# A change to a kernel

A Trainium2 kernel in raw Bass. Each change is traced through the code before it is run; then its result is given, and at the end why.

## The inputs

The reference program's inputs, by name, type and shape:

~~~text
x: float32 [64, 64, 1024]
itok_B_78_3631: int32 [64]
itok_B_0_7: int32 [64]
itok_B_2182_4065: int32 [64]
_lenS: int32 [64]
L0_cond_log_dt: float32 [64]
L0_cond_C: float32 [64, 64, 2]
L0_cond_log_A_real: float32 [64, 64]
L0_cond_A_imag: float32 [64, 64]
L0_cond_D: float32 [64]
L1_cond_W_sess: float32 [8, 64, 128]
L1_cond_b_sess: float32 [8, 128]
L1_cond_W2: float32 [128, 64]
L1_cond_b2: float32 [64]
~~~

## The kernel

This version passes the check below. Parts that the changes do not touch are left out, as marked.

~~~python
import math
from contextlib import ExitStack
import concourse.bass as bass
from concourse import mybir
F32 = mybir.dt.float32
F32R = mybir.dt.float32r
I32 = mybir.dt.int32
F16 = mybir.dt.float16
ALU = mybir.AluOpType
ACT = mybir.ActivationFunctionType
B, C, T = 64, 64, 1024
N = 64
HID, SESS = 128, 8
P = 128
HALF = T // 2
CH = T // P
DUOS = CH // 2
SPLIT = CH - 3
RAD = 32
KPAD = T + P
QUAD = 4
ROUNDS = C // QUAD
AHEAD = 2
GROUP = 8
BODIES = C // GROUP
PAIRS = C // 2
PG = GROUP // 2
STEPS = 2 * PAIRS
LEAD = 3
EARLY = C - 16
XRING = 6
DIRECT = C - 4
ZRING = 4
MAGIC = 1.5 * 2.0 ** 23
TURN = 6.283185
INV_TURN = 1.0 / (2.0 * math.pi)
LN2_HI = 0.693359375
LN2_LO = math.log(2.0) - LN2_HI
def need(eng, sem, value):
    if isinstance(value, int) and value <= 0:
        return
    eng.wait_ge(sem, value)
def build_program(nc, x, len1, sid, len2, chans, log_dt, cc, log_a, a_imag, dskip, w_sess, b_sess, w2, b2, out):
    kr = nc.dram_tensor("kr", (C, KPAD), F32, kind="Internal").ap()
    xcd = nc.dram_tensor("xcd", (B, C, T), F32, kind="Internal").ap()
    xc_rows = xcd.rearrange("b c t -> (b c) t")
    out_rows = out.rearrange("b c t -> (b c) t")
    toeplitz = bass.AP(kr.tensor, 0, [[KPAD, C], [1, P], [1, T]])
    def chunk_rows(rows, q, h, g):
        view = bass.AP(rows.tensor, 0, [[2 * T, PAIRS], [T, 2], [P, 2], [C * T, B], [2 * P, DUOS], [1, P]])
        return view[bass.ds(q, 1), h, g ^ h].rearrange("q b m t -> (q b) m t")
    ctx = ExitStack()
    with ctx:
        def sb(name, shape, dt=F32):
            return ctx.enter_context(nc.sbuf_tensor(name, shape, dt))
        def sem(name):
            return ctx.enter_context(nc.semaphore(name))
        ident = sb("ident", [P, P])
        row_t = sb("row_t", [P, T], F16)
        len1_i = sb("len1_i", [P, 1], I32)
        limit = sb("limit", [P, 2])
        sids = sb("sids", [1, B], I32)
        cols = sb("cols", [P, PAIRS, 4])
        w2_s = sb("w2_s", [HID, C])
        b2_col = sb("b2_col", [P, 1])
        ones = sb("ones", [P, P])
        duo_i = sb("duo_i", [P, DUOS, P], I32)
        chan_i = sb("chan_i", [P, 1], I32)
        chan_of = sb("chan_of", [P, 1])
        ints = sb("ints", [P, 3, B], I32)
        ints_f = sb("ints_f", [P, 3, B])
        sess_i = sb("sess_i", [SESS, 1], I32)
        sess_of = sb("sess_of", [SESS, 1])
        onehot = sb("onehot", [SESS, B])
        bs = sb("bs", [SESS, HID])
        la = sb("la", [C, N])
        ai = sb("ai", [C, N])
        ccs = sb("ccs", [C, N, 2])
        ld = sb("ld", [C, 1])
        power = sb("power", [C, 1], I32)
        tiny = sb("tiny", [C, 4])
        dt_c = sb("dt_c", [C, 1])
        small = sb("small", [C, 18, N])
        stack = sb("stack", [C, 4, P])
        zrow = sb("zrow", [C, P])
        exps_i = sb("exps_i", [P, 2, RAD], I32)
        exps = sb("exps", [P, 2, RAD])
        par = sb("par", [P, 4, C])
        phase = sb("phase", [P, 4])
        mag = sb("mag", [P, 2, C, RAD])
# ... lines 91 to 98 left out
        xin = sb("xin", [P, XRING, 2, DUOS, P])
        keep = sb("keep", [P, 2, DUOS * P], I32)
        unit = sb("unit", [P, 1])
        wf = sb("wf", [P, GROUP, T])
        wh = sb("wh", [P, 4, T], F32R)
        wl = sb("wl", [P, 4, T], F32R)
        xh = sb("xh", [P, 2, 2, CH * B], F32R)
        xl = sb("xl", [P, 2, 2, CH * B], F32R)
        xf = sb("xf", [P, 2, 2, CH * B])
        xc = sb("xc", [P, PG, T])
        hid = wf[:, 4:8].rearrange("p k (b t) -> p k b t", b=2)
        tmask = sb("tmask", [P, 2, HALF], F16)
        z = sb("z", [P, ZRING, T])
        wb = sb("wb", [P, PAIRS, HID])
        ws = sb("ws", [P, SESS, HID])
        row_i = xc[:, PG - 1, :].bitcast(I32)
        ps_t = ctx.enter_context(nc.psum_tensor("ps_t", [P, 2, 512], F32))
        ps_y = ctx.enter_context(nc.psum_tensor("ps_y", [P, 4, 512], F32))
        ps_k = ctx.enter_context(nc.psum_tensor("ps_k", [P, 2, 512], F32))
        ps_o = ps_t
        ps_row = ps_k
        ps_h = ps_y[:].rearrange("p (s b) t -> p s b t", b=2)
        in_ld = sem("in_ld")
        in_la = sem("in_la")
        in_ai = sem("in_ai")
        in_len1 = sem("in_len1")
        in_ints = sem("in_ints")
        in_sids = sem("in_sids")
# ... lines 127 to 147 left out
        k_done = sem("k_done")
        krow_done = sem("krow_done")
# ... lines 150 to 154 left out
        tables_done = sem("tables_done")
# ... lines 156 to 167 left out
        conv_done = sem("conv_done")
        y_done = sem("y_done")
        unit_done = sem("unit_done")
        d_ready = sem("d_ready")
        y_stored = [sem(f"y_stored{n}") for n in range(XRING)]
        direct_rows = [sem(f"direct_rows{n}") for n in range(2)]
        xc_loaded = [sem(f"xc_loaded{n}") for n in range(PG)]
        in_ws = sem("in_ws")
        wb_masked = sem("wb_masked")
        row_done = sem("row_done")
        mm1_done = sem("mm1_done")
        hid_done = sem("hid_done")
        mm2_done = sem("mm2_done")
        tmask_done = sem("tmask_done")
        z_done = sem("z_done")
        out_done = sem("out_done")
        last_out = sem("last_out")
        stored = [sem(f"stored{n}") for n in range(ZRING)]
        xc_pairs = xc_rows.rearrange("(q b c) t -> b c q t", b=2, c=C)
        def load_rows(queue, b, channels, done):
            queue.dma_start(xc[b * C + channels.start:b * C + channels.stop, 0:2, :], xc_pairs[b, channels, 0:2, :]
                            ).then_inc(done, 16)
        def store_part(queue, q, h, g):
            queue.dma_start(chunk_rows(xcd, q, h, g), xin[g * B:(g + 1) * B, q % XRING, h]
                            ).then_inc(y_stored[q % XRING], 16)
        def move_part(queue, c, g, n):
            h = c % 2
            to = xc[c:c + C + 1:C, n, :].rearrange("b (m v t) -> b m v t", v=2, t=P)[:, :, g ^ h, :]
            queue.dma_start(to, xin[g * B + 2 * n:g * B + 2 * n + 2, (c // 2) % XRING, h]
                            ).then_inc(direct_rows[n], 16)
        def finish_last(queue, g):
            for h in range(2):
                queue.wait_ge(y_done, C - 1 + h)
                move_part(queue, C - 2 + h, g, 0)
                if h == 0:
                    move_part(queue, C - 2 + h, g, 1)
                store_part(queue, PAIRS - 1, h, g)
                if h == 1:
                    move_part(queue, C - 2 + h, g, 1)
        def stores_of(n, pairs):
            return 64 * len(range(n, pairs, XRING))
        block = ctx.enter_context(nc.Block())
        def bodies_of(body):
            for i in range(BODIES):
                body(i)
        def blocks(w, n, odd):
            own = w[:, n, :].rearrange("p (m v t) -> p m v t", v=2, t=P)
            return own[:, :, 1, :] if odd else own[:, 1:, 0, :]
        def krows(j):
            return j if j <= AHEAD else AHEAD + (j - AHEAD) * QUAD
        def makes(i):
            return not isinstance(i, int) or i < BODIES - 1
        def pair_exists(i, k):
            return not isinstance(i, int) or PG * i + k < PAIRS
        def decays_left(i):
            return not isinstance(i, int) or i + 2 < BODIES
        MAKER = 5
        def angles(eng, own_engine, j):
            TT, TS = own_engine.tensor_tensor, own_engine.tensor_scalar
            own = par[:, 0, bass.ds(j * QUAD, QUAD)]
            need(eng, e_done, j * 1)
            TT(turns[:], own.unsqueeze(1).unsqueeze(3).to_broadcast([P, 2, QUAD, RAD]),
               exps[:].unsqueeze(2).to_broadcast([P, 2, QUAD, RAD]), ALU.mult).then_inc(maker, 1)
            eng.wait_ge(maker, j * MAKER + 1)
            TS(nearest[:, 0:2], turns[:], phase[:, 0:1], MAGIC, ALU.add, ALU.add).then_inc(maker, 1)
            TS(nearest[:, 2], turns[:, 1], phase[:, 1:2], MAGIC, ALU.add, ALU.add).then_inc(maker, 1)
        def decay_arguments(own_engine, own, done):
            own_engine.tensor_tensor(
                mag[:, :, own, :], par[:, 1, own].unsqueeze(1).unsqueeze(3).to_broadcast([P, 2, GROUP, RAD]),
                exps[:].unsqueeze(2).to_broadcast([P, 2, GROUP, RAD]), ALU.mult).then_inc(done, 1)
        @block.sync
        def _(sp):
            sp.dma_start(ld[:], log_dt.rearrange("(h a) -> h a", a=1)).then_inc(in_ld, 16)
            sp.dma_start(la[:], log_a).then_inc(in_la, 16)
            def load_w(i, k):
                if k % 2 == 0:
                    sp.wait_ge(k_stored, i * 32 + (16 * (k // 2) + 16))
                src = toeplitz[bass.ds(i * GROUP + 2 * k, 2)].rearrange("h s c -> s h c")
                sp.dma_start(wf[:, 2 * (k % PG):2 * (k % PG) + 2, :], src).then_inc(w_loaded[k % PG], 16)
            def store_kernels(j):
                sp.wait_ge(krow_done, krows(j + 1))
                sp.dma_start(kr[bass.ds(j * QUAD, QUAD), 0:T].rearrange("h (a b) -> h a b", b=RAD),
                             krow[:]).then_inc(k_stored, 16)
            def store_y(i, k):
                for h in range(2):
                    sp.wait_ge(y_done, i * GROUP + (2 * k + h + 1))
                    for g in range(2):
                        store_part(sp, i * PG + k, h, g)
            def load_first_x(k):
                for h in range(2):
                    for g in range(2):
                        sp.dma_start(xin[g * B:(g + 1) * B, k, h], chunk_rows(x, k, h, g)).then_inc(x_loaded[k], 16)
# ... lines 260 to 271 left out
            sp.wait_ge(k_stored, 16)
            sp.dma_start(wf[:, 0, :], toeplitz[0]).then_inc(w_first, 16)
            sp.dma_start(wf[:, 1, :], toeplitz[1]).then_inc(w_loaded[0], 16)
            load_w(0, 1)
            store_kernels(1)
            load_w(0, 2)
            def load_tables():
                for n, v in enumerate((len2, chans, sid)):
                    sp.dma_start(ints[:, n, :], bass.AP(v.tensor, 0, [[0, P], [1, B]])).then_inc(in_ints, 16)
                sp.dma_start(sids[:], sid.rearrange("(a b) -> a b", a=1)).then_inc(in_sids, 16)
                sp.dma_start(bs[:], b_sess).then_inc(in_late, 16)
                sp.dma_start(w2_s[:], w2).then_inc(in_late, 16)
                for b in range(2):
                    sp.dma_start(ws[b * C:(b + 1) * C], w_sess.rearrange("s c n -> c s n")).then_inc(in_ws, 16)
                sp.dma_start(b2_col[:], bass.AP(b2.tensor, 0, [[0, 2], [1, C], [1, 1]])).then_inc(in_late, 16)
            def body1(i):
                for k in range(PG):
# ... lines 289 to 296 left out
                    if isinstance(i, int) and i == BODIES - 1 and k == 1:
                        sp.wait_ge(tables_done, 1)
                        for n in range(XRING):
                            sp.wait_ge(y_stored[n], stores_of(n, EARLY // 2))
                        load_rows(sp, 0, slice(0, EARLY), early_rows)
            bodies_of(body1)
            store_y(BODIES - 1, PG - 2)
            finish_last(sp, 0)
            for n in range(XRING):
                sp.wait_ge(y_stored[n], stores_of(n, PAIRS))
            def load_pair(q):
                need(sp, out_done, 2 * (q - PG) + 2)
                sp.dma_start(xc[:, q % PG, :], xc_rows[q * P:(q + 1) * P, :]).then_inc(xc_loaded[q % PG], 16)
            def store_pair(q):
                sp.wait_ge(out_done, 2 * q + 2)
                sp.dma_start(out_rows[q * P:(q + 1) * P, :], z[:, q % ZRING, :]).then_inc(stored[q % ZRING], 16)
            for q in range(2, PG):
                load_pair(q)
            for q in range(PAIRS):
                if q + PG < PAIRS:
                    load_pair(q + PG)
                if q + 1 < PAIRS:
                    store_pair(q)
            for n in range(2):
                sp.wait_ge(out_done if n == 0 else last_out, STEPS - 1 if n == 0 else 1)
                half = slice(n * HALF, (n + 1) * HALF)
                sp.dma_start(out_rows[(PAIRS - 1) * P:PAIRS * P, half], z[:, (PAIRS - 1) % ZRING, half]
                             ).then_inc(stored[(PAIRS - 1) % ZRING], 16)
            for n in range(ZRING):
                sp.wait_ge(stored[n], 16 * (PAIRS // ZRING + (n == (PAIRS - 1) % ZRING)))
        @block.gpsimd
        def _(pool):
            nc.gpsimd.memset(dplace[:], 0.0)
            nc.gpsimd.memset(zrow[:], 0.0).then_inc(d_zero, 1)
            nc.gpsimd.memset(ones[:], 1.0).then_inc(ident_done, 1)
            pool.wait_ge(ident_done, 1)
            nc.gpsimd.affine_select(out=ident[:], in_=ones[:], compare_op=ALU.is_equal, fill=0.0, base=0,
                                    pattern=[[-1, P]], channel_multiplier=1).then_inc(ident_done, 1)
            nc.gpsimd.iota(exps_i[:, 0, :], pattern=[[-1, RAD]], base=RAD - 1, channel_multiplier=0).then_inc(iota_done, 1)
            nc.gpsimd.iota(exps_i[:, 1, :], pattern=[[-RAD, RAD]], base=RAD * (RAD - 1),
                           channel_multiplier=0).then_inc(iota_done, 1)
            nc.gpsimd.iota(duo_i[:], pattern=[[2 * P, DUOS], [1, P]], base=0, channel_multiplier=0).then_inc(iota_done, 1)
            nc.gpsimd.iota(row_i, pattern=[[1, T]], base=0, channel_multiplier=0).then_inc(iota_done, 1)
            for n in range(2):
                pool.wait_ge(iota_done, 4 + n)
                nc.gpsimd.iota(chan_i[n * C:(n + 1) * C, :], pattern=[[0, 1]], base=0,
                               channel_multiplier=1).then_inc(iota_done, 1)
            pool.wait_ge(iota_done, 6)
            nc.gpsimd.iota(sess_i[:], pattern=[[0, 1]], base=0, channel_multiplier=1).then_inc(iota_done, 1)
            pool.wait_ge(iota_done, 2)
            nc.gpsimd.tensor_copy(exps[:], exps_i[:]).then_inc(exps_done, 1)
            s = [small[:, n, :] for n in range(18)]
            c_re, c_im = ccs[:, :, 0], ccs[:, :, 1]
            pool.wait_ge(in_ai, 32)
            pool.wait_ge(abs_done, 1)
            for n, one, two in ((11, s[0], s[0]), (12, ai[:], ai[:]), (13, c_re, s[0]), (14, c_im, ai[:]),
                                (15, c_re, ai[:]), (16, c_im, s[0])):
                nc.gpsimd.tensor_tensor(s[n], one, two, ALU.mult).then_inc(coef_done, 1)
            pool.wait_ge(coef_done, 6)
            nc.gpsimd.tensor_tensor(s[11], s[11], s[12], ALU.add).then_inc(coef_done, 1)
            nc.gpsimd.tensor_tensor(s[14], s[14], s[13], ALU.subtract).then_inc(coef_done, 1)
            nc.gpsimd.tensor_tensor(s[15], s[15], s[16], ALU.add).then_inc(coef_done, 1)
            pool.wait_ge(exps_done, 1)
            pool.wait_ge(par_done, 1)
            pool.wait_ge(chain, 1)
            angles(pool, nc.gpsimd, 0)
            pool.wait_ge(in_d, 64)
            pool.wait_ge(unit_done, 1)
            nc.gpsimd.tensor_scalar(dplace[:, :, RAD - 1], dplace[:, :, RAD - 1], unit[:], None, ALU.add
                                    ).then_inc(d_ready, 1)
            pool.wait_ge(krow_done, 1)
            decay_arguments(nc.gpsimd, slice(GROUP, 2 * GROUP), mag_arg[1])
            def pick_weights(i, k):
                pair = bass.ds(i * PG + k, 1)
                for b in range(2):
                    own = slice(b * C, (b + 1) * C)
                    own_sid = pool.value_load(sids[0:1, bass.ds(i * GROUP + (2 * k + b), 1)], min_val=0, max_val=SESS - 1)
                    nc.gpsimd.tensor_tensor(wb[own, pair, :], ws[own, bass.ds(own_sid, 1), :],
                                            cols[own, pair, 2:3].to_broadcast([C, 1, HID]), ALU.mult
                                            ).then_inc(wb_masked, 1)
                    pool.wait_ge(wb_masked, i * GROUP + (2 * k + b + 1))
            def body1(i):
                for k in range(PG):
                    pool.wait_ge(y_done, i * GROUP + (2 * k + 1))
                    if k == 0 and decays_left(i):
                        decay_arguments(nc.gpsimd, bass.ds(i * GROUP + 2 * GROUP, GROUP), mag_arg[1])
                    if i == 1 and k == 0:
                        pool.wait_ge(tables_done, 1)
                        pool.wait_ge(in_sids, 16)
                        pool.wait_ge(in_ws, 32)
                    if i == BODIES - 1:
                        for n in range(2 * k, 2 * k + 2):
                            pick_weights(i - 1 + n // PG, n % PG)
                    elif i > 0:
                        pick_weights(i - 1, k)
            bodies_of(body1)
            for k in range(STEPS - 1):
                pool.wait_ge(z_done, k + 1)
                m, half = k // 2, slice((k % 2) * HALF, (k % 2 + 1) * HALF)
                nc.gpsimd.tensor_tensor(z[:, m % ZRING, half], z[:, m % ZRING, half], xc[:, m % PG, half], ALU.add
                                        ).then_inc(out_done, 1)
        @block.scalar
        def _(act):
            def load_x(i, k):
                slot = (i * PG + k) % XRING
                need(act, y_stored[slot], 64 * ((i * PG + k) // XRING))
                for h in range(2):
                    for g in range(2):
                        act.dma_start(xin[g * B:(g + 1) * B, slot, h], chunk_rows(x, i * PG + k, h, g)
                                     ).then_inc(x_loaded[slot], 16)
            act.dma_start(ai[:], a_imag).then_inc(in_ai, 16)
            act.dma_start(ccs[:], cc).then_inc(in_ai, 16)
            act.wait_ge(in_la, 16)
            nc.scalar.activation(small[:, 0, :], la[:], ACT.Exp).then_inc(abs_done, 1)
            load_x(0, 2)
            act.wait_ge(red_half, 1)
            nc.scalar.activation(small[:, 5, :], small[:, 1, :], ACT.Tanh, scale=0.5).then_inc(sin_half, 1)
            nc.scalar.activation(small[:, 6:8, :], small[:, 3:5, :], ACT.Sin, scale=TURN).then_inc(sin_half, 1)
            def waves(j):
                act.wait_ge(wave_arg, j * 2 + 1)
                nc.scalar.activation(wave[:, 0:2], wave[:, 0:2], ACT.Sin, scale=-TURN, bias=phase[:, 2:3]
                                     ).then_inc(wave_done, 1)
                act.wait_ge(wave_arg, j * 2 + 2)
                nc.scalar.activation(wave[:, 2], wave[:, 2], ACT.Sin, scale=-TURN, bias=phase[:, 3:4]
                                     ).then_inc(wave_done, 1)
            def decays(own, arg, count):
                act.wait_ge(arg, count)
                nc.scalar.activation(mag[:, :, own, :], mag[:, :, own, :], ACT.Exp).then_inc(mag_done, 1)
            def split_x(i, k):
                act.wait_ge(xt_done, i * PG + (k + 1))
                need(act, conv_done, i * GROUP + (2 * k - 2))
                nc.scalar.copy(xf[:, k % 2], ps_t[:])
                nc.scalar.copy(xh[:, k % 2], ps_t[:]).then_inc(xh_done, 1)
            decays(slice(0, GROUP), mag_arg[0], 1)
            waves(0)
# ... lines 432 to 434 left out
            def split_w(i, k):
                act.wait_ge(w_loaded[(k // 2) % PG], i * 16 + (16 * (k // GROUP) + 16))
                need(act, conv_done, i * GROUP + (k // 2 * 2 - 2))
                nc.scalar.copy(wh[:, k % 4, P:], wf[:, k % GROUP, P:]).then_inc(wh_done, 1)
            act.wait_ge(w_first, 16)
            nc.scalar.copy(blocks(wh, 0, True), blocks(wf, 0, True)).then_inc(wh_odd, 1)
            nc.scalar.copy(blocks(wh, 0, False), blocks(wf, 0, False)).then_inc(wh_done, 1)
            act.wait_ge(xt_done, 2)
            nc.scalar.copy(xf[:, 1], ps_t[:])
            split_w(0, 1)
            nc.scalar.copy(xh[:, 1], ps_t[:]).then_inc(xh_done, 1)
            def body1(i):
                for k in range(PG):
# ... lines 448 to 458 left out
                    if isinstance(i, int) and i == BODIES - 1 and k == 1:
                        act.wait_ge(tables_done, 1)
                        for n in range(XRING):
                            act.wait_ge(y_stored[n], stores_of(n, EARLY // 2))
                        load_rows(act, 1, slice(0, EARLY), early_rows)
                    if k == 2 and decays_left(i):
                        decays(bass.ds(i * GROUP + 2 * GROUP, GROUP), mag_arg[1], i + 2)
            bodies_of(body1)
            act.wait_ge(k_done, ROUNDS)
            act.wait_ge(krow_done, krows(ROUNDS))
            act.wait_ge(tables_done, 1)
            nc.scalar.copy(ps_row[:], row_t[:].rearrange("p (n t) -> p n t", n=2)).then_inc(row_done, 1)
            nc.scalar.activation(gelu_first[:], cols[:, 0, 0:1], ACT.Gelu)
            for c in range(DIRECT, C - 2):
                act.wait_ge(y_done, c + 1)
                for n in range(2):
                    for g in range(2):
                        move_part(act, c, g, n)
            for n in range(XRING):
                act.wait_ge(y_stored[n], stores_of(n, DIRECT // 2))
            for b in range(2):
                load_rows(act, b, slice(EARLY, DIRECT), late_rows)
            finish_last(act, 1)
            for k in range(STEPS):
                act.wait_ge(mm1_done, k + 1)
                need(act, mm2_done, k - 3)
                for b in range(2):
                    nc.scalar.activation(hid[:, k % 4, b, :], ps_h[:, k % 2, b, :], ACT.Gelu,
                                         bias=cols[:, k // 2, b:b + 1]).then_inc(hid_done, 1)
        @block.vector
        def _(dve):
            steps = [0]
            def link(ins):
                steps[0] += 1
                ins.then_inc(chain, 1)
                dve.wait_ge(chain, steps[0])
# ... lines 495 to 503 left out
            TT, TS, STT = nc.vector.tensor_tensor, nc.vector.tensor_scalar, nc.vector.scalar_tensor_tensor
            def reduce(j):
                dve.wait_ge(maker, j * MAKER + 2)
                STT(wave[:, 0:2], nearest[:, 0:2], MAGIC, turns[:], ALU.subtract, ALU.subtract).then_inc(wave_arg, 1)
                dve.wait_ge(maker, j * MAKER + 3)
                STT(wave[:, 2], nearest[:, 2], MAGIC, turns[:, 1], ALU.subtract, ALU.subtract).then_inc(wave_arg, 1)
            dve.wait_ge(ident_done, 2)
            nc.vector.tensor_reduce(unit[:], ident[:, RAD - 1::RAD], mybir.AxisListType.X, ALU.add).then_inc(unit_done, 1)
            whole, rem, poly = tiny[:, 0:1], tiny[:, 1:2], tiny[:, 2:3]
            dve.wait_ge(in_ld, 16)
# ... lines 514 to 569 left out
            def factors(j):
                hs = bass.ds(j * QUAD, QUAD)
                dve.wait_ge(wave_done, j * 2 + 2)
                need(dve, k_done, j * 1)
                for n in (1, 2):
                    TT(wave[:, n], wave[:, n], par[:, n + 1, hs].unsqueeze(2).to_broadcast([P, QUAD, RAD]), ALU.mult
                       ).then_inc(maker, 1)
                TT(e1[:], wave[:, 0], mag[:, 0, hs, :], ALU.mult)
                dve.wait_ge(maker, j * MAKER + 5)
                TT(wave[:, 1], wave[:, 1], wave[:, 2], ALU.add).then_inc(sum_done, 1)
                dve.wait_ge(sum_done, j + 1)
                TT(e2[:], wave[:, 1], mag[:, 1, hs, :], ALU.mult).then_inc(e_done, 1)
            def finish_kernels(j):
                dve.wait_ge(k_done, j + 1)
                need(dve, k_stored, j * 16)
                if j < AHEAD:
                    TT(krow[:], ps_k[:, 0, 0:RAD], dplace[:, j, :], ALU.add).then_inc(krow_done, 1)
                    return
                for q in range(QUAD):
                    own = slice(q * RAD, (q + 1) * RAD)
                    TT(krow[own, :], ps_k[own, 0, own], dplace[own, j, :], ALU.add).then_inc(krow_done, 1)
            def split_x(i, k):
                dve.wait_ge(xh_done, i * PG + (k + 1))
                nc.vector.tensor_tensor(xl[:, k % 2], ps_t[:], xh[:, k % 2], ALU.subtract).then_inc(xl_done, 1)
# ... lines 594 to 608 left out
            def keep_masks():
                dve.wait_ge(limit_done, 4)
                for n in range(2):
                    TS(keep[:, n], duo_i[:].rearrange("p m t -> p (m t)"), limit[:, n:n + 1], None, ALU.is_lt
                       ).then_inc(limit_done, 1)
# ... lines 614 to 627 left out
            def split_w(i, k):
                dve.wait_ge(wh_done, i * GROUP + (k + 1))
                nc.vector.tensor_tensor(wl[:, k % 4, P:], wf[:, k % GROUP, P:], wh[:, k % 4, P:],
                                        ALU.subtract).then_inc(wl_done, 1)
            def keep_y(i, k):
                nc.vector.copy_predicated(
                    xin[:, (i * PG + k // 2) % XRING, k % 2].rearrange("p m t -> p (m t)"), keep[:, k % 2],
                    ps_y[:, k % 4, ::-1]).then_inc(y_done, 1)
            def keep_pair(i, k):
                for h in range(2):
                    dve.wait_ge(conv_done, i * GROUP + (2 * k + h + 1))
                    keep_y(i, 2 * k + h)
            dve.wait_ge(wh_odd, 1)
            TT(blocks(wl, 0, True), blocks(wf, 0, True), blocks(wh, 0, True), ALU.subtract).then_inc(wl_odd, 1)
            dve.wait_ge(wh_done, 1)
            TT(blocks(wl, 0, False), blocks(wf, 0, False), blocks(wh, 0, False), ALU.subtract).then_inc(wl_done, 1)
            split_w(0, 1)
            split_x(0, 1)
            dve.wait_ge(limit_done, 6)
            def body1(i):
                for k in range(PG):
# ... lines 649 to 669 left out
                    if i == 1 and k == 2:
                        dve.wait_ge(bias_mm, 1)
                        nc.vector.tensor_copy(cols[:, :, 0:2], ps_k[:, 1, 0:B].rearrange("p (q b) -> p q b", b=2)
                                              ).then_inc(tables_done, 1)
            bodies_of(body1)
            dve.wait_ge(in_late, 48)
            dve.wait_ge(tables_done, 1)
            dve.wait_ge(row_done, 1)
            def time_mask(k):
                need(dve, z_done, k - 1)
                nc.vector.tensor_scalar(tmask[:, k % 2, :], ps_row[:, k % 2, :], cols[:, k // 2, 3:4], None, ALU.is_lt
                                        ).then_inc(tmask_done, 1)
            time_mask(0)
            for k in range(STEPS):
                m, half = (k // 2) % ZRING, slice((k % 2) * HALF, (k % 2 + 1) * HALF)
                if k + 1 < STEPS:
                    time_mask(k + 1)
                dve.wait_ge(mm2_done, k + 1)
                dve.wait_ge(tmask_done, k + 1)
                if k % 2 == 0:
                    need(dve, stored[m], 16 * (k // (2 * ZRING)))
                nc.vector.scalar_tensor_tensor(z[:, m, half], ps_o[:, k % 2, :], b2_col[:], tmask[:, k % 2, :],
                                               ALU.add, ALU.mult).then_inc(z_done, 1)
            dve.wait_ge(z_done, STEPS)
            last = (PAIRS - 1) % ZRING
            TT(z[:, last, HALF:], z[:, last, HALF:], xc[:, PG - 1, HALF:], ALU.add).then_inc(last_out, 1)
        @block.tensor
        def _(pe):
            def transpose_x(i, k):
                need(pe, xl_done, i * PG + k)
                slot = (i * PG + k) % XRING
                pe.wait_ge(x_loaded[slot], 64 * ((i * PG + k) // XRING) + 64)
                for h in range(2):
                    for m in range(DUOS):
                        to = m if h == 0 else DUOS - 1 - m
                        last = nc.tensor.transpose(ps_t[:, h, to * P:(to + 1) * P], xin[:, slot, h, m, :], ident[:])
                last.then_inc(xt_done, 1)
            def kernels(j):
                pe.wait_ge(e_done, j + 1)
                need(pe, krow_done, krows(j))
                if j >= AHEAD:
                    nc.tensor.matmul(ps_k[:, 0, 0:QUAD * RAD], e2[:].rearrange("p q a -> p (q a)"),
                                     e1[:].rearrange("p q b -> p (q b)"), start=True, stop=True).then_inc(k_done, 1)
                    return
                for q in range(QUAD):
                    last = nc.tensor.matmul(ps_k[RAD * q:RAD * (q + 1), 0, 0:RAD], e2[:, q, :], e1[:, q, :],
                                            start=True, stop=True)
                last.then_inc(k_done, 1)
            pe.wait_ge(ident_done, 2)
            for n in range(2):
                pe.wait_ge(stack_done, 2 * n + 2)
                if n == 1:
                    pe.wait_ge(par_done, 1)
                for q in (2 * n, 2 * n + 1):
                    last = nc.tensor.transpose(ps_k[:, 1, q * C:(q + 1) * C], stack[:, q, :], ident[0:C, 0:C])
                last.then_inc(par_t, 1)
                if n == 0:
                    transpose_x(0, 0)
# ... lines 728 to 731 left out
            def conv(i, k):
                xs = k % 2
                pe.wait_ge(xl_done, i * PG + (k + 1))
                need(pe, y_done, i * GROUP + (2 * k - 2))
                def lags(w, n, c, duos):
                    own = w[:, n, :].rearrange("p (m v t) -> p m v t", v=2, t=P)
                    return own[:, (c + 1) // 2:(c + 1) // 2 + duos, (c + 1) % 2, :]
                def duo_product(h, c):
                    duos = (CH - c) // 2
                    dst = ps_y[:, 2 * (k % 2) + h, 0:duos * P].rearrange("p (m t) -> p m t", t=P)
                    cols = slice(c * B, (c + 2) * B) if h == 0 else slice((CH - 2 - c) * B, (CH - c) * B)
                    if c >= SPLIT:
                        return nc.tensor.matmul(dst, xf[:, xs, h, cols], lags(wf, 2 * k + h, c, duos),
                                                start=False, stop=(c == CH - 2))
                    for t, (w, v) in enumerate(((wh, xh), (wl, xh), (wh, xl))):
                        last = nc.tensor.matmul(dst, v[:, xs, h, cols], lags(w, (2 * k + h) % 4, c, duos),
                                                start=(c == 0 and t == 0), stop=False)
                    return last
                if i + k == 0:
                    pe.wait_ge(wl_odd, 1)
                    for c in (0, 2, 4):
                        duo_product(0, c)
                pe.wait_ge(wl_done, i * GROUP + (2 * k + 1))
                for c in (1, 3) if i + k == 0 else range(SPLIT):
                    duo_product(0, c)
                if i == 0 and k == 1:
                    kernels(AHEAD)
                pe.wait_ge(wl_done, i * GROUP + (2 * k + 2))
                duo_product(1, 0)
                for h in range(2):
# ... lines 762 to 765 left out
                for c in range(SPLIT, CH - 1):
                    last = duo_product(0, c)
                last.then_inc(conv_done, 1)
                for c in range(1, CH - 1):
                    last = duo_product(1, c)
                last.then_inc(conv_done, 1)
            def body1(i):
                for k in range(PG):
                    if pair_exists(i, k + 1) and not (isinstance(i, int) and i == 0 and k == 0):
                        transpose_x(i, k + 1)
                    if k % 2 == 1 and makes(i) and i + k > 1:
                        kernels(i * 2 + (k // 2 + AHEAD))
                    conv(i, k)
                    if i == 1 and k == 1:
                        pe.wait_ge(onehot_done, 1)
                        pe.wait_ge(in_late, 48)
                        nc.tensor.matmul(ps_k[:, 1, 0:B], bs[:], onehot[:], start=True, stop=True).then_inc(bias_mm, 1)
            bodies_of(body1)
            pe.wait_ge(xl_done, PAIRS)
            for _ in range(3):
                nc.tensor.matmul(ps_o[:, 0, :], ident[:], xf[:, 0, 0, :], start=True, stop=True)
            pe.wait_ge(y_done, C)
            pe.wait_ge(wb_masked, (BODIES - 1) * GROUP)
            def hidden(k):
                q, half = k // 2, slice((k % 2) * HALF, (k % 2 + 1) * HALF)
                need(pe, hid_done, 2 * (k - 2) + 2)
                if k % 2 == 0 and q == PAIRS - PG:
                    pe.wait_ge(wb_masked, B)
                if k == 0:
                    pe.wait_ge(early_rows, 32)
                    pe.wait_ge(late_rows, 32)
                    pe.wait_ge(direct_rows[0], 128)
                elif k == 2:
                    pe.wait_ge(direct_rows[1], 128)
                elif k % 2 == 0 and q > 1:
                    pe.wait_ge(xc_loaded[q % PG], 16 * (q // PG + (q % PG > 1)))
                for b in range(2):
                    own = slice(b * C, (b + 1) * C)
                    last = nc.tensor.matmul(ps_h[:, k % 2, b, :], wb[own, q, :], xc[own, q % PG, half],
                                            start=True, stop=True)
                last.then_inc(mm1_done, 1)
            def outputs(k):
                pe.wait_ge(hid_done, 2 * k + 2)
                need(pe, z_done, k - 1)
                for b in range(2):
                    last = nc.tensor.matmul(ps_o[b * C:(b + 1) * C, k % 2, :], w2_s[:], hid[:, k % 4, b, :],
                                            start=True, stop=True)
                last.then_inc(mm2_done, 1)
            for k in range(2):
                hidden(k)
            for q in range(PAIRS):
                if q + 1 < PAIRS:
                    for k in range(2 * q + 2, 2 * q + 4):
                        hidden(k)
                for k in range(2 * q, 2 * q + 2):
                    outputs(k)
_INS = ["x", "itok_B_78_3631", "itok_B_0_7", "itok_B_2182_4065", "_lenS", "L0_cond_log_dt", "L0_cond_C",
        "L0_cond_log_A_real", "L0_cond_A_imag", "L0_cond_D", "L1_cond_W_sess", "L1_cond_b_sess", "L1_cond_W2",
        "L1_cond_b2"]
def kernel(**inputs):
    import numpy as np
    import concourse.bacc as bacc
# ... lines 828 to 830 left out
    for name in _INS:
        a = np.ascontiguousarray(inputs[name])
        arrays[f"in_{name}"] = a
        args.append(nc.dram_tensor(f"in_{name}", a.shape, mybir.dt.from_np(a.dtype), kind="ExternalInput").ap())
    args.append(nc.dram_tensor("out_0", (B, C, T), F32, kind="ExternalOutput").ap())
# ... lines 836 to 840 left out
~~~

## The check

Each version is built for the chip and then run in the instruction-level simulator with its race detector on. The run must end, and the outputs must be finite and agree with the reference within bounds. A version can fail by a data race, a semaphore race, a deadlock, NaN or inf, wrong values, a read of memory that it has not written, or a refusal by the build. The simulator fills memory that was never written with NaN and refuses most reads of bytes that still belong to an earlier tile.

## Change 1, to the kernel above

~~~diff
--- before.py
+++ after.py
@@ -1,4 +1,5 @@
 import math
+from collections import namedtuple
 from contextlib import ExitStack
 import concourse.bass as bass
 from concourse import mybir
@@ -6,6 +7,7 @@
 F32R = mybir.dt.float32r
 I32 = mybir.dt.int32
 F16 = mybir.dt.float16
+U8 = mybir.dt.uint8
 ALU = mybir.AluOpType
 ACT = mybir.ActivationFunctionType
 B, C, T = 64, 64, 1024
@@ -25,12 +27,14 @@
 BODIES = C // GROUP
 PAIRS = C // 2
 PG = GROUP // 2
-STEPS = 2 * PAIRS
 LEAD = 3
 EARLY = C - 16
 XRING = 6
 DIRECT = C - 4
 ZRING = 4
+UNIT = 256
+FIVE = 5
+CRING = 2 * PG
 MAGIC = 1.5 * 2.0 ** 23
 TURN = 6.283185
 INV_TURN = 1.0 / (2.0 * math.pi)
@@ -64,7 +68,6 @@
         w2_s = sb("w2_s", [HID, C])
         b2_col = sb("b2_col", [P, 1])
         ones = sb("ones", [P, P])
-        duo_i = sb("duo_i", [P, DUOS, P], I32)
         chan_i = sb("chan_i", [P, 1], I32)
         chan_of = sb("chan_of", [P, 1])
         ints = sb("ints", [P, 3, B], I32)
@@ -73,15 +76,10 @@
         sess_of = sb("sess_of", [SESS, 1])
         onehot = sb("onehot", [SESS, B])
         bs = sb("bs", [SESS, HID])
-        la = sb("la", [C, N])
-        ai = sb("ai", [C, N])
-        ccs = sb("ccs", [C, N, 2])
         ld = sb("ld", [C, 1])
         power = sb("power", [C, 1], I32)
         tiny = sb("tiny", [C, 4])
         dt_c = sb("dt_c", [C, 1])
-        small = sb("small", [C, 18, N])
-        stack = sb("stack", [C, 4, P])
         zrow = sb("zrow", [C, P])
         exps_i = sb("exps_i", [P, 2, RAD], I32)
         exps = sb("exps", [P, 2, RAD])
@@ -104,20 +102,69 @@
         wl = sb("wl", [P, 4, T], F32R)
         xh = sb("xh", [P, 2, 2, CH * B], F32R)
         xl = sb("xl", [P, 2, 2, CH * B], F32R)
+        early_w = wf[:, 4:6].rearrange("p k t -> p (k t)")
+        small = early_w[0:C, 0:18 * N].rearrange("c (k n) -> c k n", n=N)
+        stack = early_w[0:C, 18 * N:18 * N + 4 * P].rearrange("c (q p) -> c q p", q=4)
+        la, ai = (early_w[0:C, 18 * N + 4 * P + n * N:18 * N + 4 * P + (n + 1) * N] for n in range(2))
+        ccs = early_w[0:C, 20 * N + 4 * P:22 * N + 4 * P].rearrange("c (n v) -> c n v", v=2)
         xf = sb("xf", [P, 2, 2, CH * B])
         xc = sb("xc", [P, PG, T])
-        hid = wf[:, 4:8].rearrange("p k (b t) -> p k b t", b=2)
-        tmask = sb("tmask", [P, 2, HALF], F16)
-        z = sb("z", [P, ZRING, T])
+        hid = wf[:, 3:8].rearrange("p k t -> p (k t)").rearrange("p (g b t) -> p g b t", g=2, b=2)
+        z = xin[:, XRING - ZRING:].rearrange("p s h m t -> p s (h m t)")
+        tmask = sb("tmask", [P, PAIRS, T], U8)
         wb = sb("wb", [P, PAIRS, HID])
         ws = sb("ws", [P, SESS, HID])
         row_i = xc[:, PG - 1, :].bitcast(I32)
+        duo_i = xc[:, PG - 2, 0:DUOS * P].bitcast(I32).rearrange("p (m t) -> p m t", m=DUOS)
         ps_t = ctx.enter_context(nc.psum_tensor("ps_t", [P, 2, 512], F32))
         ps_y = ctx.enter_context(nc.psum_tensor("ps_y", [P, 4, 512], F32))
         ps_k = ctx.enter_context(nc.psum_tensor("ps_k", [P, 2, 512], F32))
-        ps_o = ps_t
-        ps_row = ps_k
-        ps_h = ps_y[:].rearrange("p (s b) t -> p s b t", b=2)
+        def xc_of(q):
+            n = q % CRING
+            return xc[:, n, :] if n < PG else wl[:, n - PG, :].bitcast(F32)
+        early = [(q, n) for q in range(2) for n in range(4)]
+        units = early + [(q, n) for q in range(2, PAIRS) for n in range(4)]
+        counts = [4] + [FIVE] * ((len(units) - 8) // FIVE) + [4]
+        assert sum(counts) == len(units)
+        Piece = namedtuple("Piece", "q start width group slot at")
+        def pieces_of_groups():
+            made, first = [], 0
+            for g, count in enumerate(counts):
+                runs = []
+                for n, (q, u) in enumerate(units[first:first + count]):
+                    joins = runs and runs[-1] == (q, u - 1, 1) and not (g == len(counts) - 1 and n == count - 1)
+                    if joins:
+                        runs[-1] = (q, u - 1, 2)
+                    else:
+                        runs.append((q, u, 1))
+                first += count
+                free, at = [0, 1], 0
+                for q, u, wide in runs:
+                    slot = free.pop(0) if wide == 2 or 2 in [m.slot for m in made if m.group == g] else 2
+                    made.append(Piece(q, u * UNIT, wide * UNIT, g, slot, at))
+                    at += wide * UNIT
+            return made
+        pieces = pieces_of_groups()
+        COUNT = len(pieces)
+        def ends_of(q):
+            return 1 + max(n for n, p in enumerate(pieces) if p.q == q)
+        def before_in_slot(n):
+            return max((m + 1 for m in range(n) if pieces[m].slot == pieces[n].slot), default=0)
+        def before_group(g):
+            return sum(p.group < g for p in pieces)
+        def columns(n):
+            return slice(pieces[n].start, pieces[n].start + pieces[n].width)
+        def hid_bank(n, b):
+            p = pieces[n]
+            if p.slot < 2:
+                return ps_y[:, 2 * p.slot + b, 0:p.width]
+            return ps_k[:, b, b * UNIT:(b + 1) * UNIT]
+        def out_bank(n):
+            p = pieces[n]
+            return ps_t[:, p.slot, 0:p.width] if p.slot < 2 else ps_k[:, 1, 0:UNIT]
+        def hid_of(n, b):
+            p = pieces[n]
+            return hid[:, p.group % 2, b, p.at:p.at + p.width]
         in_ld = sem("in_ld")
         in_la = sem("in_la")
         in_ai = sem("in_ai")
@@ -171,10 +218,9 @@
         d_ready = sem("d_ready")
         y_stored = [sem(f"y_stored{n}") for n in range(XRING)]
         direct_rows = [sem(f"direct_rows{n}") for n in range(2)]
-        xc_loaded = [sem(f"xc_loaded{n}") for n in range(PG)]
+        xc_loaded = [sem(f"xc_loaded{n}") for n in range(CRING)]
         in_ws = sem("in_ws")
         wb_masked = sem("wb_masked")
-        row_done = sem("row_done")
         mm1_done = sem("mm1_done")
         hid_done = sem("hid_done")
         mm2_done = sem("mm2_done")
@@ -305,25 +351,28 @@
             for n in range(XRING):
                 sp.wait_ge(y_stored[n], stores_of(n, PAIRS))
             def load_pair(q):
-                need(sp, out_done, 2 * (q - PG) + 2)
-                sp.dma_start(xc[:, q % PG, :], xc_rows[q * P:(q + 1) * P, :]).then_inc(xc_loaded[q % PG], 16)
+                if q >= CRING:
+                    sp.wait_ge(out_done, ends_of(q - CRING))
+                sp.dma_start(xc_of(q), xc_rows[q * P:(q + 1) * P, :]).then_inc(xc_loaded[q % CRING], 16)
             def store_pair(q):
-                sp.wait_ge(out_done, 2 * q + 2)
+                sp.wait_ge(out_done, ends_of(q))
                 sp.dma_start(out_rows[q * P:(q + 1) * P, :], z[:, q % ZRING, :]).then_inc(stored[q % ZRING], 16)
-            for q in range(2, PG):
+            sp.wait_ge(conv_done, C)
+            for q in range(2, CRING):
                 load_pair(q)
             for q in range(PAIRS):
-                if q + PG < PAIRS:
-                    load_pair(q + PG)
+                if q + CRING < PAIRS:
+                    load_pair(q + CRING)
                 if q + 1 < PAIRS:
                     store_pair(q)
-            for n in range(2):
-                sp.wait_ge(out_done if n == 0 else last_out, STEPS - 1 if n == 0 else 1)
-                half = slice(n * HALF, (n + 1) * HALF)
-                sp.dma_start(out_rows[(PAIRS - 1) * P:PAIRS * P, half], z[:, (PAIRS - 1) % ZRING, half]
-                             ).then_inc(stored[(PAIRS - 1) % ZRING], 16)
+            last = (PAIRS - 1) % ZRING
+            own = [n for n in range(COUNT) if pieces[n].q == PAIRS - 1]
+            for n in own:
+                sp.wait_ge(last_out if n == COUNT - 1 else out_done, 1 if n == COUNT - 1 else n + 1)
+                sp.dma_start(out_rows[(PAIRS - 1) * P:PAIRS * P, columns(n)], z[:, last, columns(n)]
+                             ).then_inc(stored[last], 16)
             for n in range(ZRING):
-                sp.wait_ge(stored[n], 16 * (PAIRS // ZRING + (n == (PAIRS - 1) % ZRING)))
+                sp.wait_ge(stored[n], 16 * (PAIRS // ZRING + (len(own) - 1) * (n == last)))
         @block.gpsimd
         def _(pool):
             nc.gpsimd.memset(dplace[:], 0.0)
@@ -366,6 +415,8 @@
                                     ).then_inc(d_ready, 1)
             pool.wait_ge(krow_done, 1)
             decay_arguments(nc.gpsimd, slice(GROUP, 2 * GROUP), mag_arg[1])
+            def time_mask(q):
+                nc.gpsimd.tensor_scalar(tmask[:, q, :], row_t[:], cols[:, q, 3:4], None, ALU.is_lt).then_inc(tmask_done, 1)
             def pick_weights(i, k):
                 pair = bass.ds(i * PG + k, 1)
                 for b in range(2):
@@ -387,13 +438,15 @@
                     if i == BODIES - 1:
                         for n in range(2 * k, 2 * k + 2):
                             pick_weights(i - 1 + n // PG, n % PG)
+                            time_mask(PG * (i - 1) + n)
                     elif i > 0:
                         pick_weights(i - 1, k)
+                        time_mask(PG * (i - 1) + k)
             bodies_of(body1)
-            for k in range(STEPS - 1):
-                pool.wait_ge(z_done, k + 1)
-                m, half = k // 2, slice((k % 2) * HALF, (k % 2 + 1) * HALF)
-                nc.gpsimd.tensor_tensor(z[:, m % ZRING, half], z[:, m % ZRING, half], xc[:, m % PG, half], ALU.add
+            for n in range(COUNT - 1):
+                pool.wait_ge(z_done, n + 1)
+                q, own = pieces[n].q, columns(n)
+                nc.gpsimd.tensor_tensor(z[:, q % ZRING, own], z[:, q % ZRING, own], xc_of(q)[:, own], ALU.add
                                         ).then_inc(out_done, 1)
         @block.scalar
         def _(act):
@@ -464,10 +517,7 @@
                     if k == 2 and decays_left(i):
                         decays(bass.ds(i * GROUP + 2 * GROUP, GROUP), mag_arg[1], i + 2)
             bodies_of(body1)
-            act.wait_ge(k_done, ROUNDS)
-            act.wait_ge(krow_done, krows(ROUNDS))
             act.wait_ge(tables_done, 1)
-            nc.scalar.copy(ps_row[:], row_t[:].rearrange("p (n t) -> p n t", n=2)).then_inc(row_done, 1)
             nc.scalar.activation(gelu_first[:], cols[:, 0, 0:1], ACT.Gelu)
             for c in range(DIRECT, C - 2):
                 act.wait_ge(y_done, c + 1)
@@ -479,12 +529,12 @@
             for b in range(2):
                 load_rows(act, b, slice(EARLY, DIRECT), late_rows)
             finish_last(act, 1)
-            for k in range(STEPS):
-                act.wait_ge(mm1_done, k + 1)
-                need(act, mm2_done, k - 3)
+            for n in range(COUNT):
+                act.wait_ge(mm1_done, n + 1)
+                need(act, mm2_done, before_group(pieces[n].group - 1))
                 for b in range(2):
-                    nc.scalar.activation(hid[:, k % 4, b, :], ps_h[:, k % 2, b, :], ACT.Gelu,
-                                         bias=cols[:, k // 2, b:b + 1]).then_inc(hid_done, 1)
+                    nc.scalar.activation(hid_of(n, b), hid_bank(n, b), ACT.Gelu, bias=cols[:, pieces[n].q, b:b + 1]
+                                         ).then_inc(hid_done, 1)
         @block.vector
         def _(dve):
             steps = [0]
@@ -674,25 +724,18 @@
             bodies_of(body1)
             dve.wait_ge(in_late, 48)
             dve.wait_ge(tables_done, 1)
-            dve.wait_ge(row_done, 1)
-            def time_mask(k):
-                need(dve, z_done, k - 1)
-                nc.vector.tensor_scalar(tmask[:, k % 2, :], ps_row[:, k % 2, :], cols[:, k // 2, 3:4], None, ALU.is_lt
-                                        ).then_inc(tmask_done, 1)
-            time_mask(0)
-            for k in range(STEPS):
-                m, half = (k // 2) % ZRING, slice((k % 2) * HALF, (k % 2 + 1) * HALF)
-                if k + 1 < STEPS:
-                    time_mask(k + 1)
-                dve.wait_ge(mm2_done, k + 1)
-                dve.wait_ge(tmask_done, k + 1)
-                if k % 2 == 0:
-                    need(dve, stored[m], 16 * (k // (2 * ZRING)))
-                nc.vector.scalar_tensor_tensor(z[:, m, half], ps_o[:, k % 2, :], b2_col[:], tmask[:, k % 2, :],
+            for n in range(XRING - ZRING, XRING):
+                dve.wait_ge(y_stored[n], stores_of(n, PAIRS))
+            for n in range(COUNT):
+                q, own = pieces[n].q, columns(n)
+                dve.wait_ge(mm2_done, n + 1)
+                dve.wait_ge(tmask_done, q + 1)
+                need(dve, stored[q % ZRING], 16 * (q // ZRING))
+                nc.vector.scalar_tensor_tensor(z[:, q % ZRING, own], out_bank(n), b2_col[:], tmask[:, q, own],
                                                ALU.add, ALU.mult).then_inc(z_done, 1)
-            dve.wait_ge(z_done, STEPS)
-            last = (PAIRS - 1) % ZRING
-            TT(z[:, last, HALF:], z[:, last, HALF:], xc[:, PG - 1, HALF:], ALU.add).then_inc(last_out, 1)
+            dve.wait_ge(z_done, COUNT)
+            q, own = pieces[COUNT - 1].q, columns(COUNT - 1)
+            TT(z[:, q % ZRING, own], z[:, q % ZRING, own], xc_of(q)[:, own], ALU.add).then_inc(last_out, 1)
         @block.tensor
         def _(pe):
             def transpose_x(i, k):
@@ -783,42 +826,42 @@
             bodies_of(body1)
             pe.wait_ge(xl_done, PAIRS)
             for _ in range(3):
-                nc.tensor.matmul(ps_o[:, 0, :], ident[:], xf[:, 0, 0, :], start=True, stop=True)
+                nc.tensor.matmul(ps_t[:, 0, :], ident[:], xf[:, 0, 0, :], start=True, stop=True)
             pe.wait_ge(y_done, C)
             pe.wait_ge(wb_masked, (BODIES - 1) * GROUP)
-            def hidden(k):
-                q, half = k // 2, slice((k % 2) * HALF, (k % 2 + 1) * HALF)
-                need(pe, hid_done, 2 * (k - 2) + 2)
-                if k % 2 == 0 and q == PAIRS - PG:
+            pe.wait_ge(krow_done, krows(ROUNDS))
+            pe.wait_ge(tables_done, 1)
+            def hidden(n):
+                q, own = pieces[n].q, columns(n)
+                need(pe, hid_done, 2 * before_in_slot(n))
+                if q == PAIRS - PG:
                     pe.wait_ge(wb_masked, B)
-                if k == 0:
+                if n == 0:
                     pe.wait_ge(early_rows, 32)
                     pe.wait_ge(late_rows, 32)
-                    pe.wait_ge(direct_rows[0], 128)
-                elif k == 2:
-                    pe.wait_ge(direct_rows[1], 128)
-                elif k % 2 == 0 and q > 1:
-                    pe.wait_ge(xc_loaded[q % PG], 16 * (q // PG + (q % PG > 1)))
+                if q < 2:
+                    pe.wait_ge(direct_rows[q], 128)
+                else:
+                    pe.wait_ge(xc_loaded[q % CRING], 16 * (q // CRING + (q % CRING > 1)))
                 for b in range(2):
-                    own = slice(b * C, (b + 1) * C)
-                    last = nc.tensor.matmul(ps_h[:, k % 2, b, :], wb[own, q, :], xc[own, q % PG, half],
-                                            start=True, stop=True)
+                    rows = slice(b * C, (b + 1) * C)
+                    last = nc.tensor.matmul(hid_bank(n, b), wb[rows, q, :], xc_of(q)[rows, own], start=True, stop=True)
                 last.then_inc(mm1_done, 1)
-            def outputs(k):
-                pe.wait_ge(hid_done, 2 * k + 2)
-                need(pe, z_done, k - 1)
+            def outputs(n):
+                pe.wait_ge(hid_done, 2 * n + 2)
+                need(pe, z_done, before_in_slot(n))
                 for b in range(2):
-                    last = nc.tensor.matmul(ps_o[b * C:(b + 1) * C, k % 2, :], w2_s[:], hid[:, k % 4, b, :],
-                                            start=True, stop=True)
+                    last = nc.tensor.matmul(out_bank(n)[b * C:(b + 1) * C], w2_s[:], hid_of(n, b), start=True, stop=True)
                 last.then_inc(mm2_done, 1)
-            for k in range(2):
-                hidden(k)
-            for q in range(PAIRS):
-                if q + 1 < PAIRS:
-                    for k in range(2 * q + 2, 2 * q + 4):
-                        hidden(k)
-                for k in range(2 * q, 2 * q + 2):
-                    outputs(k)
+            groups = [[n for n in range(COUNT) if pieces[n].group == g] for g in range(len(counts))]
+            for n in groups[0]:
+                hidden(n)
+            for g, group in enumerate(groups):
+                if g + 1 < len(groups):
+                    for n in groups[g + 1]:
+                        hidden(n)
+                for n in group:
+                    outputs(n)
 _INS = ["x", "itok_B_78_3631", "itok_B_0_7", "itok_B_2182_4065", "_lenS", "L0_cond_log_dt", "L0_cond_C",
         "L0_cond_log_A_real", "L0_cond_A_imag", "L0_cond_D", "L1_cond_W_sess", "L1_cond_b_sess", "L1_cond_W2",
         "L1_cond_b2"]
~~~

### Trace

1. Diff, in order.
   - Constants: `STEPS` is removed. `UNIT`, `FIVE`, `CRING`=8 and `U8` are added.
   - SBUF: `la, ai, ccs, small, stack` become views of `wf[:,4:6]`. `duo_i` becomes a view of `xc` slot 2, `hid` of `wf[:,3:8]`, and `z` of `xin` slots 2-5. `tmask` grows to [P,32,1024] U8.
   - Piece tables: `hid_bank` and `out_bank` place slots 0 and 1 in `ps_y`/`ps_t` and slot 2 in `ps_k`.
   - Semaphores: `xc_loaded` has 8 entries, and `row_done` is removed.
   - sync: 8-deep loads (upper four in `wl`), and the last pair is stored in pieces.
   - gpsimd: masks per pair, adds per piece.
   - scalar: Gelu per piece, and the row copy is removed. vector: masks removed, waits on `y_stored[2..5]`.
   - tensor: `hidden`/`outputs` per piece, driven by groups.

2. Piece tables. There are 128 units, and `counts` is 4 + 24·5 + 4 = 128.
   - Group 0: (0,0,2) slot 0, (0,2,2) slot 1.
   - Group 1: (1,0,2) slot 0, (1,2,2) slot 1, (2,0,1) slot 2.
   - Group 2: (2,1,2) slot 0, (2,3,1) slot 2, (3,0,2) slot 1.
   - Group 3: (3,2,2) slot 0, (4,0,2) slot 1, (4,2,1) slot 2.
   - Group 4: (4,3,1) slot 2, then (5,0,2) and (5,2,2) in slots 0 and 1. Group 5 starts at (6,0) and the pattern repeats.
   - Group 25: (31,0,2) slot 0, (31,2,1) slot 2, (31,3,1) slot 1, because the last join is refused.

   The `free` list never runs out. A full group fills 1280 columns, and `hid` is 5120 = 2·2·1280.

3. Early views. `small` covers 0:1152, `stack` 1152:1664, `la`/`ai` 1664:1792 and `ccs` 1792:1920, inside 2048. Does `load_w(0, 2)`, which writes `wf[:,4:6]`, land on live data? It follows `store_kernels(1)` and waits for `k_stored` 32. Two kernel rounds need `par`, which comes from the `stack` transposes, which come from `small`. The printed readers are therefore upstream; lines 514 to 569 are left out.

4. `duo_i` is 512 int32 in `xc` slot 2, apart from `row_i` in slot 3. `keep_masks` reads it before the bodies (`limit_done` 6). The next printed writer is `load_pair(2)`, after `conv_done` C. Direct rows touch slots 0 and 1 only.

5. `z` over `xin`. Direct moves read pairs 30 and 31, which are slots 30%6=0 and 31%6=1. `z` uses 2-5, whose last pairs are 26-29. The vector queue waits `y_stored[n]` for `stores_of(n, PAIRS)` before the first write, so the stores have read those bytes.

6. `xc_of` over `wl`. sync waits `conv_done` C before loading pairs 4-7. Matmuls complete in program order, as the Trainium skill's TensorE page states, so the `wl` reads are over. Counts: q=2 waits 16, q=8 waits 16 (slot 0 never loaded before), q=10 waits 32, q=31 waits 64 (loads 7, 15, 23, 31). A reload of q waits `ends_of(q - 8)` in `out_done`, when the add has read the slot.

7. `hid` over `wf`. Gelu waits `mm1_done`, and `hidden` follows all conv matmuls on the tensor queue. Group g+1 waits for `mm2_done` of every piece below group g, which includes g-1 of the same half.

8. Stores and liveness. `stored[3]` gets pairs 3..27 (7 stores) plus 3 pieces, so 10; the wait asks 16·(8+2). Other slots get 8. For z, q=4 waits `stored[0]` 16; store 0 waits `out_done` 2, preceded on sync by `load_pair(8)` with the same value. `out_done` reaches COUNT-1, and `ends_of(30)` is lower. Groups: hidden(g+1) waits for Gelu(g), Gelu(g) needs outputs below g-1, and those are already issued. No cycle appears.

9. Masks. Bodies 1-6 make pairs 0-23, and body 7 makes 24-31: 32 increments, with the vector queue waiting `q + 1`. GpSimd reads SBUF only. `tables_done` precedes the first mask. The writers of `row_t` and `cols[...,3]` are left out, so nothing is concluded about them.

10. Space. Removed: 2048+256+256+512+4608+2048+2048+16384 = 28160 bytes. Added: 32768. Growth is 4608. The total cannot be formed, since lines 91 to 98 are missing.

11. PSUM slot 2. `return ps_k[:, b, b * UNIT:(b + 1) * UNIT]` puts b=0 in bank 0 columns 0:256 and b=1 in bank 1 columns 256:512. `ps_k[:, 1, 0:UNIT]` puts the output in bank 1 columns 0:256. Bytes are disjoint, but bank 1 is shared over the same partitions: the hidden product uses all 128, and the output uses both halves. Entry is guarded by `krow_done` 58 (2+14·4) and `tables_done`.

12. Is the use of bank 1 ordered between engines? Take groups 3 and 4.
   - The tensor queue issues hidden(4): piece (4,3,1), slot 2, writes bank 1 first. It then issues outputs(3), whose piece (4,2,1) writes bank 1 columns 0:256.
   - `outputs` waits `hid_done` 2n+2 for its own group 3 piece and `z_done` of the earlier slot 2 piece. It does not wait for Gelu of (4,3).
   - Gelu of (4,3) b=1 reads bank 1 columns 256:512 after `mm1_done`. Its `mm2_done` wait covers groups below 3 only.
   - So the ScalarE read and the TensorE write of bank 1 have no order, nor does the VectorE read of the output against that Gelu.
   - Also, hidden(4) may write bank 1 while VectorE reads the output of (2,3), since hidden does not wait on `z_done`.

13. Does disjointness of columns save it? The Trainium skill's PSUM page says it does not: two engines on one bank and quadrant collide even at disjoint columns, with an error and wrong data. The earlier code shows the same care: the second pair of stack transposes, at columns 128:256 of `ps_k` bank 1, waits `par_done`, though the first pair's bytes are 0:128. The previous tail gave each step its own banks.

14. Is it reached in time? ScalarE handles Gelu(4) straight after Gelu(3), and outputs(3) becomes runnable exactly then. Group 4 has its slot 2 piece first, a pattern that recurs every four groups; an overlap is possible.

15. Weighing. Counts, rings and moved views close. The unordered sharing of `ps_k` bank 1 among TensorE, ScalarE and VectorE is the one fault found. It would show as a PSUM bank conflict under the race detector, first at around groups 1 and 2. The doubt is whether the detector works by bank or by bytes; by bytes, the version should pass. The forecast is a data race.

Verdict before the run: it fails with a data race (chance of passing: 40 in 100).

### Result

The version failed with a data race.

~~~text
PsumBankConflict: PSUM bank conflict (core 0): Activation READ(ps_k) and the earlier PE WRITE(ps_k) both use PSUM bank 7, partitions 0-31, and nothing orders them: the earlier instruction is PE instruction #1464 and engine Activation is only synchronized with PE instructions through #1457.
Prior Instruction I-5649 :  PE Matmult wait:S[hid_done]>=10 out=[dt.float32@ps_k_set+512:[[1024, 64], [1, 256]]] in=[dt.float32@wf_set+6656:[[8192, 128], [1, 256]], dt.float32@w2_s_set:[[64, 128], [1, 64]]] start_tensor_calc=True stop_tensor_calc=True tile_size=(128, 64) tile_position=(0, 0) 
Current Instruction I-2523 : ACT Activation out=[dt.float32@wf_set+4864:[[8192, 128], [1, 256]]] in=[dt.float32@ps_k_set+768:[[1024, 128], [1, 256]], dt.float32@cols_set+9:[[128, 128], [1, 1]], 1, 0] func=ActivationFunctionType.Gelu  update:S[hid_done]++1
~~~

## Trying a fix

Step 12 found it: `outputs(4)` (`hid_done` 10) writes `ps_k+512`, while Gelu of piece 6, b=1, reads `ps_k+768`, both bank 7. A repair needs outputs alone there. Both hidden halves take bank 6; being different row tiles, they need a completion wait between them.

~~~diff
--- before.py
+++ after.py
@@ -159,5 +159,5 @@
             if p.slot < 2:
                 return ps_y[:, 2 * p.slot + b, 0:p.width]
-            return ps_k[:, b, b * UNIT:(b + 1) * UNIT]
+            return ps_k[:, 0, b * UNIT:(b + 1) * UNIT]
         def out_bank(n):
             p = pieces[n]
@@ -222,4 +222,5 @@
         in_ws = sem("in_ws")
         wb_masked = sem("wb_masked")
+        half_done = sem("half_done")
         mm1_done = sem("mm1_done")
         hid_done = sem("hid_done")
@@ -847,4 +848,7 @@
                     rows = slice(b * C, (b + 1) * C)
                     last = nc.tensor.matmul(hid_bank(n, b), wb[rows, q, :], xc_of(q)[rows, own], start=True, stop=True)
+                    if b == 0 and pieces[n].slot == 2:
+                        last.then_inc(half_done, 1)
+                        pe.wait_ge(half_done, sum(p.slot == 2 for p in pieces[:n + 1]))
                 last.then_inc(mm1_done, 1)
             def outputs(n):
~~~

Bank 6 now passes between TensorE and Gelu through `mm1_done` and `hid_done`; bank 7 passes between TensorE and VectorE through `mm2_done` and `z_done`. The new wait counts only slot 2 pieces issued so far, so it cannot deadlock. It needs one more semaphore. The remaining risk is a later fault in the tail, such as masks or ring reuse, that the early stop hid; the printed counts close, so a pass is likely. Chance of passing: 84 in 100.

The patched version passed the check.

The run confirms the cure: slot 2's hidden halves and output no longer share a bank; the patched version was not run on a chip. "A repair needs outputs alone there" is too strong: with the old layout, waits in both directions between `hidden`, Gelu, `outputs` and VectorE would also do. The patch gives up the overlap of slot 2's two hidden matmuls. No run tested the `half_done` wait apart from the new layout.

## Why change 1 failed

The deciding rule is the PSUM page's of the Trainium skill: two engines on one bank and quadrant collide even at disjoint columns, with an error and wrong data. A chip would be harmed whenever the accesses overlap (not run).

Before the change, `ps_h` and `ps_o` gave each step's hidden halves and output separate banks, and `row_done` ordered ScalarE's copy into `ps_row` before VectorE's reads.

The trace in hindsight. The forecast was right. Steps 11 and 12 decided it, and both hold: bank 1 of `ps_k` is shared, and `outputs` has no wait on the next group's Gelu. Step 15 placed the first conflict "around groups 1 and 2", which is where it came.

The result settles step 15's doubt: the detector objects by bank, since the two accesses have disjoint columns. Step 12's further fault, `hidden` writing bank 1 while VectorE reads an earlier output, was real in the code though not reported; in the patched version the hidden product no longer uses that bank. Steps 3 and 9 leaned partly on left-out lines and said so. Step 14's likelihood of overlap on a chip was not run.

To carry over. When a change packs two kinds of tile into one PSUM bank, check that waits order every two accesses by different engines to one bank and quadrant, including across pipelined groups and when the bank is used again; disjoint columns do not replace that order. Two TensorE writes from different row tiles of one tiling mode into one bank and quadrant need an order too.
